# A change to a kernel

A Trainium2 kernel in raw Bass. Each change is traced through the code before it is run; then its result is given, and at the end why.

## The inputs

From the reference program:

~~~python
kernel_name = 'mk_cond_seq_d2_seqx_r2_331cf4'
~~~

The reference program's inputs, by name, type and shape:

~~~text
x: float32 [4, 1024, 512]
cond_1024: float32 [4, 512]
L0_cond_ln_g: float32 [512]
L0_cond_ln_b: float32 [512]
L0_cond_Wg: float32 [512, 512]
L0_cond_bg: float32 [512]
L0_cond_Wb: float32 [512, 512]
L0_cond_bb: float32 [512]
L0_cond_Wqkv: float32 [1536, 512]
L0_cond_bqkv: float32 [1536]
L0_cond_Wp: float32 [512, 512]
L0_cond_bp: float32 [512]
L0_cond_W1: float32 [2048, 512]
L0_cond_b1: float32 [2048]
L0_cond_W2: float32 [512, 2048]
L0_cond_b2: float32 [512]
L1_cond_g1: float32 [512]
L1_cond_w_ada1: float32 [1024, 512]
L1_cond_b_ada1: float32 [1024]
L1_cond_w_qkv: float32 [1536, 512]
L1_cond_b_qkv: float32 [1536]
L1_cond_w_proj: float32 [512, 512]
L1_cond_b_proj: float32 [512]
L1_cond_g2: float32 [512]
L1_cond_w_ada2: float32 [1024, 512]
L1_cond_b_ada2: float32 [1024]
L1_cond_w_fc1: float32 [2048, 512]
L1_cond_b_fc1: float32 [2048]
L1_cond_w_fc2: float32 [512, 2048]
L1_cond_b_fc2: float32 [512]
~~~

## The kernel

This version passes the check below. Parts that the changes do not touch are left out, as marked.

~~~python
from contextlib import ExitStack
from itertools import islice
import concourse.bass as bass
from concourse import mybir
FP32, BF16, F32R = mybir.dt.float32, mybir.dt.bfloat16, mybir.dt.float32r
ALU = mybir.AluOpType
ACT = mybir.ActivationFunctionType
AX = mybir.AxisListType
P = 128
B, T, D = 4, 1024, 512
H, HD = 16, 32
FF = 2048
TT = T // P
KC = D // P
FC = FF // P
HALF = 512
# ... lines 17 to 19 left out
CHUNKS = 16
# ... lines 21 to 32 left out
PIECES = [[(W_AT[name], a, c, *SHAPES[name]) for name in names for _, k, n in [TERNARY[W_AT[name]]]
# ... lines 34 to 39 left out
    def __init__(self, eng, sem, start=0, total=None):
        self.eng, self.sem, self.start, self.total, self.n = eng, sem, start, total, 0
# ... lines 42 to 66 left out
def rows(ap, n):
    return ap.rearrange("(a n) -> a n", a=1).broadcast_to([n, ap.shape[0]])
# ... lines 69 to 71 left out
def prepare(nc, ins, mods, wq, dws):
    Pending.mods, Pending.wq, Pending.dws = mods, wq, dws
    Pending.xq = nc.dram_tensor("xq1", [B, P, TT, D], BF16).ap()
    Pending.dq_row = nc.dram_tensor("dq1_row", [B, T], FP32).ap()
    Pending.dq_col = nc.dram_tensor("dq1_col", [B, P, TT], FP32).ap()
    Pending.w_hi = nc.dram_tensor("w0_hi", [P, 6, T], FP32).ap()
class Attention:
# ... lines 79 to 88 left out
    PER_HALF = 3
# ... lines 90 to 102 left out
    def __init__(self, nc, ctx, sems, name, scale, out_scale, ident, stage, staged, values, tok, ps, prior=None, apart=False):
        sb = lambda n, s, d: ctx.enter_context(nc.sbuf_tensor(name + n, s, d))
        sem = lambda n: sems.new(name + n)
        self.nc, self.scale, self.out_scale, self.ident = nc, scale, out_scale, ident
# ... lines 107 to 190 left out
    def load(self, sp, b, N, row, j):
# ... lines 192 to 196 left out
        for dst, at, src in ((self.q, 0, self.qh), (self.q, 1, self.qh), (self.q, 2, self.ql),
                             (self.k, 0, self.kh), (self.k, 1, self.kl), (self.k, 2, self.kh)):
            sp.dma_start(dst[j][HD * at:HD * at + HD, :].bitcast(FP32),
                         src[r, row, :].bitcast(FP32)).then_inc(self.s_load[j], 16)
# ... lines 201 to 204 left out
    def first_loads(self, sp, b, some=range(3)):
        for j in some:
            self.load(sp, b, H * b + j, 0, j)
    def run_sp(self, sp, b, late, after, extra=None, ready=None):
        if ready:
            ready()
        def head(i, k, N, ok, steps):
            if ok(k + 3):
                self.load(sp, b, N + 3, i + (k + 3) // NJ, (k + 3) % NJ)
            elif ok(k + 2):
                for j in range(NJ):
                    sp.wait_ge(self.s_load[j], self.LD * NQ * (b + 1))
                late()
# ... lines 218 to 229 left out
    def key_tile(self, u, kt):
        return self.p[:, 4 * u + kt // 2, kt % 2 * HALF:(kt % 2 + 1) * HALF]
# ... lines 232 to 284 left out
    def max_chunk(self, pe, N, k, c, round_):
# ... lines 286 to 288 left out
        at = CHUNKS * k + c
        pe.wait_ge(self.s_mxr, CHUNKS * N + c - self.mx_back[at] + 1 + self.MX_CREDIT)
        t, half = c // 2, c % 2
        pe.matmul(self.mx[self.mx_ring[at]], self.q[j][0:96, t * P:(t + 1) * P],
                  self.k[j][0:96, half * HALF:(half + 1) * HALF], start=True, stop=True).then_inc(self.s_mx, 1)
    def m_transpose(self, pe, N, u):
        pe.wait_ge(self.s_mlo, N + 1)
        pe.transpose(self.mt_ps[u], self.mh[:, :].bitcast(FP32), self.ident).then_inc(self.s_mt, 1)
    def scores(self, pe, N, k, s, r, round_):
        u, kt = s // 4, 2 * (s % 4) + r
        n, j = TT * u + kt, k % NJ
        at = CHUNKS * k + n
        pe.wait_ge(self.s_exp, CHUNKS * N + n - self.st_back[at] + 1 + self.EXP_CREDIT)
        if n == 0:
            pe.wait_ge(self.s_m[j], 16 * (round_ + 1))
        pe.matmul(self.st[self.st_ring[at]], self.k[j][0:98, kt * P:(kt + 1) * P],
                  self.q[j][0:98, u * HALF:(u + 1) * HALF], start=True, stop=True).then_inc(self.s_st, 1)
    def values_round(self, pe, E, r):
# ... lines 307 to 316 left out
        for c, (half, kt) in enumerate(self.VALUES[r]):
            rounds = [n for n in range(self.ROUNDS) if self.VALUES[n][c][0] == half]
            at = [j for j in used if j // self.PER_HALF == half]
            tile, weights = ((self.sum[:, self.SUM_AT[at[0]], :], self.ones[:, :]) if kt == self.SUM else
                             (self.key_tile(half % 2, kt), self.weights(E % H + half // 2, kt)))
            mm = pe.matmul(self.ot[half % 2][HD * c:HD * (c + 1), :], weights, tile, start=r == rounds[0], stop=r == rounds[-1])
        mm.then_inc(self.s_pv, 1)
    def out_transpose(self, pe, U, u):
        pe.wait_ge(self.s_ots, U + 1 + 1)
        for t in range(4):
            for c in range(P // HD):
                mm = pe.matmul(self.ot[u][HD * c:HD * (c + 1), t * (HD + 1):(t + 1) * (HD + 1)],
                               self.ots[:, u, t * P + HD * c:t * P + HD * (c + 1)], self.fold[:, u, :], start=True, stop=True)
        mm.then_inc(self.s_otr, 1)
# ... lines 331 to 370 left out
    def exp(self, act, k, N, M, s, r):
# ... lines 372 to 375 left out
        act.activation(self.key_tile(u, kt), self.st[self.st_ring[CHUNKS * k + n]], ACT.Exp, scale=self.scale).then_inc(self.s_exp, 1)
# ... lines 377 to 383 left out
    def warm(self, act, b):
        act.wait_ge(self.s_one, b)
        act.activation(self.one[:, :], self.ident[:, 0:1], ACT.Exp).then_inc(self.s_one, 1)
# ... lines 387 to 454 left out
def layer0(nc, ins, mod, x_in, x_out, ss1, ident, ps):
    ctx, sems = ExitStack(), Semaphores(nc)
    with ctx:
        sb = lambda n, s, d: ctx.enter_context(nc.sbuf_tensor("a_" + n, s, d))
        sem = lambda n: sems.new("a_" + n)
        def shared(name, shape, other, wanted):
            at = -(-nc.sbuf_base // 32) * 32
            return sb(name, shape, FP32), nc.alloc_sbuf_tensor_at("a_" + other, wanted, F32R, offset=at)
        keep = Pending.shared = ExitStack()
        def kept(name, shape, other, wanted):
            at = -(-nc.sbuf_base // 32) * 32
            return keep.enter_context(nc.sbuf_tensor(name, shape, FP32)), nc.alloc_sbuf_tensor_at("a_" + other, wanted, F32R, offset=at)
        Pending.xv, h_lo = kept("xv", [P, TT, D], "h_lo", [P, TT, KC, P])
        Pending.tok, h_hi = kept("tok", [P, TT, D], "h_hi", [P, KC, T])
        xv, tok, h_lo, h_hi = Pending.xv[:, :, :], Pending.tok[:, :, :], h_lo[:, :, :, :], h_hi[:, :, :]
        Pending.stage_at = nc.sbuf_base
        stage = Pending.stage = [keep.enter_context(nc.sbuf_tensor(n, [P, KC, T], F32R)) for n in ("qh", "ql", "kh", "kl")]
        s_hi, s_lo = sem("hi"), sem("lo")
        att = Pending.att = Attention(nc, keep, sems, "a_", 1.0, float(D) ** -0.5, ident, stage, (s_hi, s_lo), xv, tok, ps)
# ... lines 474 to 477 left out
        bqk = sb("bqk", [P, 2 * KC], FP32)
        bv = sb("bv", [P, D], FP32)
# ... lines 480 to 482 left out
        cT = sb("cT", [P, KC, B], FP32)
# ... lines 484 to 494 left out
        late = [t[:, :, :].bitcast(FP32).rearrange("p k t -> p (k t)") for t in stage]
        wp = late[0][:, 0:KC * D].rearrange("p (k n) -> p k n", k=KC)
        mod_r = late[0][:, KC * D:(KC + 2) * D].rearrange("p (i d) -> p i d", i=2)
        bp = late[0][:, (KC + 2) * D:(KC + 3) * D]
        oT = late[1].rearrange("p (k t) -> p k t", k=KC)
        h1 = late[2].rearrange("p (t d) -> p t d", t=TT)
        xn = late[3].rearrange("p (t d) -> p t d", t=TT)
# ... lines 502 to 508 stand in the diff
        rs = [sb(f"rs{i}", [P, TT], FP32) for i in range(2)]
        nm = sb("nm", [P, TT], FP32)
        nmx = sb("nmx", [P, TT], FP32)
        st1 = sb("st1", [P, TT, 6], FP32)
        s_w, s_late = sem("w_in"), sem("late_in")
# ... lines 514 to 518 left out
        s_tr, s_trA, s_trF, s_trG, s_trD = sem("tr"), sem("trA"), sem("trF"), sem("trG"), sem("trD")
        s_nm = sem("nm")
        s_ghi, s_glo, s_ones = sem("w_hi"), sem("w_lo"), sem("ones")
        s_gin, s_gout = [sem(f"w_hi_in{g}") for g in range(5)], [sem(f"w_hi_out{g}") for g in range(5)]
        s_qk, s_next = sem("qk"), sem("next_in")
        s_vp, s_val = sem("vp"), sem("val")
# ... lines 525 to 531 stand in the diff
        s_vw, s_clip, s_tern, s_wout = (sem(n) for n in ("v_weights", "clip", "tern", "wout"))
        s_emb, s_ve, s_mode, s_mte, s_rowse = (sem(n) for n in ("emb", "v_emb", "mod_e", "mod_e_t", "rows_e"))
        s_g1_in, s_sd2, s_v1, s_n1, s_n2 = (sem(n) for n in ("g1_in", "sd2", "v_next", "n1", "n2"))
# ... lines 535 to 538 left out
        UN = 2 * KC
        Y_BANK = (3, 4, 5, 0, 1, 2, 6, 7)
        tail_home = lambda b, t: ps[:, Y_BANK[t], :] if t < 6 or b == B - 1 else xs[:, t, :]
        FRONT_BANK = lambda b: Y_BANK if b else tuple(range(UN))
# ... lines 543 to 545 left out
        T_BANK = (3, 4, 5, 3, 4, 5, 6, 7)
# ... lines 547 to 570 left out
        cut = lambda t, g: t[:, :, 0:2 * D].rearrange("p k (s q c) -> p k s q c", s=2, q=KC)[:, :, :, g, :]
        SD_AT, NORM_AT, LARGEST_AT, SCALE_AT, BITS_AT, DQT_AT, DQROW_AT = 2, 3, 7, 15, 16, 16, 18
        dq_ps = ps[0:TT, 7, P:2 * P]
# ... lines 574 to 587 stand in the diff
        across = lambda name, n=KC, at=0: vT[:, ROW[name] + at:ROW[name] + at + n].rearrange("p (c a) -> p c a", a=1).broadcast_to([P, n, B])
        along = lambda i, n: cs[:, i, :].rearrange("p (a b) -> p a b", a=1).broadcast_to([P, n, B])
        table = lambda t, i: t.rearrange("p (b i k) -> p i k b", b=B, i=2)[:, i, :, :]
        mod_col = lambda b, i, k: mod_p[:, 2 * KC * b + KC * i + k:2 * KC * b + KC * i + k + 1]
        UNITS = [(m, c) for q in range(KC) for c in range(2) for m in (q, KC + q)]
# ... lines 593 to 599 stand in the diff
            for b in range(B):
                batch(b, b == B - 1)
        with nc.Block() as block:
            @block.sync
            def _(sp):
                def front(b):
                    sp.dma_start(xn, x_in[bass.ds(b * T, T), :].rearrange("(t p) d -> p t d", p=P)).then_inc(s_x, 16)
                def weights(b, some):
                    for j in some:
                        i, a, c, k, n = PIECES[b][j]
                        sp.dma_start(piece(b, j).rearrange("p (k n) -> p k n", k=k),
                                     ins["w_" + TERNARY[i][0]][a * P:(a + k) * P, c:c + n].rearrange("(k p) n -> p k n", p=P)).then_inc(s_wl, 16)
# ... lines 612 to 619 left out
                def first(b):
                    for lo, landed in ((0, s_x0), (4, s_x)):
                        sp.dma_start(xn[:, lo:lo + 4, :], x_in[lo * P:(lo + 4) * P, :].rearrange("(t p) d -> p t d", p=P)).then_inc(landed, 16)
                    sp.dma_start(cT[:, :, :], ins["cT"].rearrange("(k p) b -> p k b", p=P)).then_inc(s_ct, 16)
                    for i, (n, landed) in enumerate((("wgT", s_wg), ("wbT", s_wb))):
                        sp.dma_start(wgb[:, i, :, :], ins[n].rearrange("(k p) n -> p k n", p=P)).then_inc(landed, 16)
# ... lines 626 to 634 stand in the diff
                def quantized(b):
                    if b < B - 1:
                        sp.wait_ge(s_wout, 16 * (2 + done(b + 1) - done(1) + 2))
# ... lines 638 to 645 left out
                def batch(b, last):
                    def late():
                        if not last:
                            front(b + 1)
                        sp.wait_ge(s_mout, 16)
                        sp.dma_start(h1, x_in[bass.ds(b * T, T), :].rearrange("(t p) d -> p t d", p=P)).then_inc(s_res, 16)
                        sp.dma_start(wp, ins["wpT"].rearrange("(k p) n -> p k n", p=P)).then_inc(s_late, 16)
                        sp.dma_start(mod_r.rearrange("p i d -> p (i d)"),
                                     mod[bass.ds(b, 1), :, :].rearrange("a i d -> a (i d)").broadcast_to([P, 2 * D])).then_inc(s_late, 16)
                        sp.dma_start(bp, rows(ins["bp"], P)).then_inc(s_late, 16)
# ... lines 656 to 678 left out
                    att.run_sp(sp, b, late, after, ready=ready)
# ... lines 680 to 690 left out
                    sp.dma_start(g1.rearrange("p i d -> p (i d)"), rows(mods[1][b, :, :].rearrange("i d -> (i d)"), P)).then_inc(s_g1_in, 16)
# ... lines 692 to 705 left out
            def _(pool):
# ... lines 707 to 714 left out
                def batch(b, last):
# ... lines 716 to 722 left out
                    if b == 0:
                        pool.wait_ge(s_rowse, 1)
# ... lines 725 to 757 left out
            def _(pe):
                def front(b, some):
                    for n in some:
                        c, k = HALVES[n]
                        if k == 0:
                            pe.wait_ge(s_z, TT * b + 4 * (c + 1))
                        if b == 0 and n == 4:
                            pe.wait_ge(s_mod0, 1)
                            pe.transpose(mod0_ps, mod_p[:, :], ident).then_inc(s_mt0, 1)
                            pe.wait_ge(s_unit, 1)
                            pe.wait_ge(s_cd, 1)
                            pe.matmul(cam_ps, unit[0:B, :], cam[:, 1:1 + B], start=True, stop=True).then_inc(s_cb, 1)
                        if b == 0 and n == 7:
                            pe.wait_ge(s_rows0, 1)
                        if b and n < 6:
                            pe.wait_ge(s_gm, TT * (b - 1) + n + 1)
                        elif b:
                            pe.wait_ge(s_h1, TT * (b - 1) + n + 1)
                        for i in range(4):
                            mm = pe.transpose(ps[:, FRONT_BANK(b)[n], i * P:(i + 1) * P], xn[:, 4 * c + i, k * P:(k + 1) * P], ident)
                        mm.then_inc(s_tr, 1)
                def tokens(b, i):
# ... lines 780 to 788 left out
                    for n in range(4):
                        mm = pe.transpose(ps[:, T_BANK[i], n * P:(n + 1) * P], tok[:, 4 * c + n, k * P:(k + 1) * P], ident)
                    mm.then_inc(s_op, 1)
                def projected(b, t, k):
# ... lines 793 to 804 left out
                    mm = pe.matmul(ps[:, Y_BANK[t], :], oT[:, k, t * P:(t + 1) * P], wp[:, k, :], start=k == 0, stop=k == KC - 1)
                    if k == KC - 1:
                        mm.then_inc(s_y, 1)
                def token_scales(b):
                    pe.wait_ge(s_dq, b + 1)
                    pe.transpose(dq_ps, am1[:, 4, :], ident).then_inc(s_dqt, 1)
# ... lines 811 to 829 stand in the diff
                    def ready(g, i):
                        if b == 0:
                            pe.wait_ge((s_ghi, s_glo)[i], KC + 2 if g == KC else g + 1)
                        elif i == 0:
                            pe.wait_ge(s_gin[g], (32 if g == KC else 16) * b)
                    for v in range(2 * UN + TT):
                        g = min(v // 4, KC)
                        if v in (0, 2):
                            pe.wait_ge(s_trA, UN * b + KC * (v // 2 + 1))
# ... lines 839 to 847 left out
                        for i, (hw, hh) in enumerate(((True, True), (False, True), (True, False))):
# ... lines 849 to 852 left out
                            for k in range(KC):
                                if v < 2 * UN:
                                    m, c = UNITS[v]
                                    lhs = group(g)[:, k, m // KC, :] if hw else w_lo[:, k, m * P:(m + 1) * P]
                                    rhs = h_hi[:, k, c * HALF:(c + 1) * HALF] if hh else h_lo[:, 4 * c:4 * c + 4, k, :]
                                else:
                                    t = v - 2 * UN
                                    lhs = h_hi[:, k, t * P:(t + 1) * P] if hh else h_lo[:, t, k, :]
                                    rhs = value_hi(k // 2)[:, k % 2, :] if hw else w_lo[:, k, 2 * D:3 * D]
                                mm = pe.matmul(ps[:, bank(b, v), :], lhs, rhs, start=(i, k) == (0, 0), stop=(i, k) == (2, KC - 1))
                        mm.then_inc(s_qk if v < 2 * UN else s_vp, 1)
                        if 0 <= v - PRE < att.PRELUDE:
                            att.prelude_pe(pe, b, v - PRE)
                        if v == TOT_AT[b]:
                            for j, (i, _, _, _, _) in enumerate(PIECES[b]):
                                pe.wait_ge(s_wsum, done(b) + j + 1)
                                mm = pe.matmul(total(i), unit[:, :], part[:, b, j:j + 1], start=j == 0 or PIECES[b][j - 1][0] != i,
                                               stop=j + 1 == len(PIECES[b]) or PIECES[b][j + 1][0] != i)
                            mm.then_inc(s_tot, 1)
                        if b == 0 and v == EMB_AT:
                            pe.wait_ge(s_tern, len(PIECES[0]))
                            pe.wait_ge(s_inv, len(STREAMS[0]))
                            for i in range(2):
                                for c in range(2 * KC):
                                    for k in range(KC):
                                        mm = pe.matmul(emb_ps[:, i, c, :],
                                                       ternary(0, 2 * i + k // 2)[:, k % 2 * 2 * D + c * P:k % 2 * 2 * D + (c + 1) * P],
                                                       cqT[:, k, :], start=k == 0, stop=k == KC - 1)
                            mm.then_inc(s_emb, 1)
                        if b == 0 and v == MTE_AT:
                            pe.wait_ge(s_mode, 1)
# ... lines 884 to 890 stand in the diff
                            att.m_transpose(pe, H * b, 1)
                    pe.wait_ge(s_val, TT * (b + 1))
                    def extra(k, s):
                        if (k, s) in TOKENS_AT:
                            tokens(b, TOKENS_AT[k, s])
                        for t, c in PART_AT.get((k, s), ()):
                            projected(b, t, c)
                    att.run_pe(pe, b, extra)
# ... lines 899 to 902 left out
                    for t in range(TT):
                        for c in range(KC - 1 if t < 3 else 0, KC):
                            projected(b, t, c)
                        if not last and t >= 3:
                            front(b + 1, (t - 3,))
                    if not last:
                        front(b + 1, range(5, UN))
# ... lines 910 to 913 left out
            def _(act):
                def roots(b):
                    act.wait_ge(s_var, b + 1)
                    act.activation(sd[0][:, :], mv[0][:, :, 1], ACT.Sqrt, bias=LN_EPS).then_inc(s_sd, 1)
                def modulate(b, some):
                    for n in some:
                        c, k = HALVES[n]
                        to, at = h_hi[:, k, c * HALF:(c + 1) * HALF], ps[:, FRONT_BANK(b)[n], :]
                        if n in EXACT(b):
                            act.wait_ge(s_trG, exacts(b, n) + 1)
                            act.activation(to, at, ACT.Copy).then_inc(s_trA, 1)
                            continue
                        act.wait_ge(s_tr, UN * b + n + 1)
                        act.activation(to, at, ACT.Identity,
                                       bias=mod_col(b, 1, k), scale=mod_col(b, 0, k)).then_inc(s_trA, 1)
                        act.activation(at, at, ACT.Identity,
                                       bias=mod_col(b, 1, k), scale=mod_col(b, 0, k)).then_inc(s_trF, 1)
# ... lines 931 to 945 left out
                    act.activation(att.ots[:, t % 2, :], xs[:, t, :], ACT.Square, accum_out=ss1[:, bass.ds(TT * b + t, 1)]).then_inc(s_ss, 1)
                def root(b):
                    act.wait_ge(s_ss, TT * (b + 1) + 1)
# ... lines 949 to 958 stand in the diff
                def batch(b, last):
                    def unit_work(v):
                        if v in SUM_AT[b]:
# ... lines 962 to 964 left out
                        if v in ROUND_AT[b]:
# ... lines 966 to 971 left out
                            act.activation(piece(b, j), piece(b, j), ACT.Identity, bias=MAGIC, scale=inv[:, i:i + 1]).then_inc(s_wr, 1)
# ... lines 973 to 976 left out
                    for v, (m, c) in enumerate(UNITS):
# ... lines 978 to 980 left out
                        hi = stage[0] if m < KC else stage[2]
                        act.activation(hi[:, m % KC, c * HALF:(c + 1) * HALF], ps[:, bank(b, v), :], ACT.Identity,
                                       bias=bqk[:, m:m + 1]).then_inc(s_hi, 1)
# ... lines 984 to 998 left out
                    def normalize(t):
                        act.wait_ge(s_nmx, b + 1)
                        act.activation(xn[:, t, :], xn[:, t, :], ACT.Identity, bias=nmx[:, t:t + 1], scale=rs[0][:, t:t + 1]).then_inc(s_z, 1)
# ... lines 1002 to 1004 left out
                    for i in range(EARLY, len(TOKENS)):
                        k, c = TOKENS[i]
                        act.wait_ge(s_op, len(TOKENS) * b + i + 1)
                        act.activation(oT[:, k, c * HALF:(c + 1) * HALF], ps[:, T_BANK[i], :], ACT.Copy).then_inc(s_opA, 1)
                    for t in range(TT + 5 if last else TT + 1):
# ... lines 1010 to 1012 left out
                        if 1 <= t <= TT:
                            act.wait_ge(s_nm, TT * b + t)
                            act.activation(tail_home(b, t - 1), h1[:, t - 1, :], ACT.Identity, bias=nm[:, t - 1:t], scale=rs[1][:, t - 1:t]).then_inc(s_zt, 1)
                        if t < TT:
                            act.wait_ge(s_var1, TT * b + t + 1)
                            act.activation(sd[1][:, t:t + 1], mv[1][:, t, 1:2], ACT.Sqrt, bias=LN_EPS).then_inc(s_sd1, 1)
                        if 3 <= t < (TT + 3 if last else TT):
# ... lines 1020 to 1022 left out
                            if last:
                                act.wait_ge(s_ss, TT * b + t - 2 + 1)
                                act.activation(r1[:, 0, t - 3:t - 2], ss1[:, TT * b + t - 3:TT * b + t - 2], ACT.Sqrt, bias=RMS_EPS, scale=1.0 / D).then_inc(s_sd2, 1)
                        if last and t >= 4 and t - 4 < TT:
                            act.wait_ge(s_rr, t - 3)
                            act.activation(ps[:, Y_BANK[t - 4], :], xs[:, t - 4, :], ACT.Copy, scale=r1[:, 1, t - 4:t - 3]).then_inc(s_xr, 1)
                        if not last and 4 <= t:
                            modulate(b + 1, (t - 4,))
# ... lines 1031 to 1033 left out
                    if not last:
                        modulate(b + 1, range(5, UN))
# ... lines 1036 to 1045 left out
            def _(dve):
# ... lines 1047 to 1065 left out
                def exact(b, n):
                    k, at = HALVES[n][1], ps[:, FRONT_BANK(b)[n], :]
                    dve.wait_ge(s_tr, UN * b + n + 1)
                    dve.tensor_scalar(at, at, mod_col(b, 0, k), mod_col(b, 1, k), ALU.mult, ALU.add).then_inc(s_trG, 1)
                def rest(b, n):
                    c, k = HALVES[n]
                    dve.wait_ge(s_trA, UN * b + n + 1)
                    if n not in EXACT(b):
                        dve.wait_ge(s_trF, UN * b + n + 1 - exacts(b, n))
                    dve.tensor_tensor(h_lo[:, 4 * c:4 * c + 4, k, :], ps[:, FRONT_BANK(b)[n], :].rearrange("p (t c) -> p t c", c=P),
                                      h_hi[:, k, c * HALF:(c + 1) * HALF].rearrange("p (t c) -> p t c", c=P),
                                      ALU.subtract).then_inc(s_trD, 1)
                def modulate(b, half):
                    for k in range(KC):
                        if half == 0:
                            exact(b, KC + k)
                        rest(b, KC * half + k)
                def split(g):
# ... lines 1084 to 1086 left out
                        return
                    for i in range(2):
                        dve.wait_ge(s_ghi, KC + i + 1)
# ... lines 1090 to 1098 stand in the diff
                    dve.tensor_scalar(cam[:, 1:1 + B], ident[0:B, 0:B], cam[:, 0:1], None, ALU.mult).then_inc(s_cd, 1)
                    dve.wait_ge(s_vt_ps, 1)
                    ch.mark(dve.tensor_copy(vT[:, :], vec_ps))
# ... lines 1102 to 1107 left out
                def condition_bits(ch):
# ... lines 1109 to 1114 left out
                    ch.mark(dve.tensor_tensor(emb[:, 0, 0:KC, :], cT[:, :, :], along(2, KC), ALU.mult))
                    ch.wait()
                    ch.mark(dve.tensor_scalar(emb[:, 0, KC:2 * KC, :], emb[:, 0, 0:KC, :], MAGIC, None, ALU.add))
                    ch.wait()
# ... lines 1119 to 1125 stand in the diff
                    ch.wait()
                    ch.mark(dve.tensor_tensor(table(mod_p[:, :], 0), gam, across("ln_g"), ALU.mult))
                    ch.mark(dve.tensor_tensor(gam, gam, across("ln_b"), ALU.mult))
# ... lines 1129 to 1180 left out
                def first(b):
# ... lines 1182 to 1185 left out
                    dve.wait_ge(s_x0, 16)
                    for t in range(TT):
                        if t == 4:
                            dve.wait_ge(s_x, 16)
                        stats(ch, t)
                    aggregate(ch)
# ... lines 1192 to 1204 stand in the diff
                            m, c = UNITS[v]
                            dve.wait_ge(s_hi, 2 * UN * b + v + 1)
                            hi, lo = stage[0:2] if m < KC else stage[2:4]
                            cols = slice(c * HALF, (c + 1) * HALF)
                            dve.scalar_tensor_tensor(lo[:, m % KC, cols], ps[:, bank(b, v), :], bqk[:, m:m + 1],
                                                     hi[:, m % KC, cols], ALU.add, ALU.subtract).then_inc(s_lo, 1)
                        else:
                            t = v - 2 * UN
                            dve.wait_ge(s_vp, TT * b + t + 1)
                            dve.tensor_tensor(xv[:, t, :], ps[:, bank(b, v), :], bv[:, :], ALU.add).then_inc(s_val, 1)
# ... lines 1215 to 1244 left out
                        if v in TERN_AT[b]:
                            n = TERN_AT[b].index(v)
# ... lines 1247 to 1255 left out
                        if b == 0 and v == MODE_AT:
                            embeddings()
                        if b == 0 and v == ROWSE_AT:
                            dve.wait_ge(s_mte, 1)
                            dve.wait_ge(s_mout, 16)
                            dve.tensor_copy(mod_t[:, :], mode_ps).then_inc(s_rowse, 1)
# ... lines 1262 to 1270 left out
                    def extra(k, s):
                        if (k, s) in COPIED_AT:
# ... lines 1273 to 1275 left out
                            dve.tensor_copy(oT[:, n, c * HALF:(c + 1) * HALF], ps[:, T_BANK[i], :]).then_inc(s_opD, 1)
# ... lines 1277 to 1330 left out
def layer1a(nc, ins, mod, wq, dws, x_in, x_out, ss1, ss2, ident, identb, ps):
    ctx, sems = ExitStack(), Semaphores(nc)
    with ctx:
        sb = lambda n, s, d: ctx.enter_context(nc.sbuf_tensor("b_" + n, s, d))
        sem = lambda n: sems.new("b_" + n)
        xv, tok, stage, w, wp = Pending.xv, Pending.tok, Pending.stage, Pending.w, Pending.wp
        s_hi, s_lo = sem("hi"), sem("lo")
        att = Attention(nc, ctx, sems, "b_", float(HD) ** -0.5, 1.0, ident, stage, (s_hi, s_lo), xv, tok, ps, Pending.att, apart=True)
        loaded = sb("loaded", [P, KC, 4 * D], BF16)
        xqT = sb("xqT", [P, KC, T], BF16)
        bqk = sb("bqk", [P, 2 * KC], FP32)
# ... lines 1342 to 1347 left out
        late = [t[:, :, :].bitcast(FP32).rearrange("p k t -> p (k t)") for t in stage]
        xq = late[2][:, 0:2 * T].bitcast(BF16).rearrange("p (t d) -> p t d", t=TT)
        xq = [xq[:, t, :] for t in range(TT)]
        bp = late[2][:, 3 * T:3 * T + D]
        s_w, s_late, s_bv = sem("bqk_in"), sem("late_in"), sem("bv_in")
# ... lines 1353 to 1357 left out
        UN = 4 * KC
# ... lines 1359 to 1366 left out
        at = lambda name, shape, dtype, offset: nc.alloc_sbuf_tensor_at("b_" + name, shape, dtype, offset=offset)
        next_w1 = Pending.w1 = at("next_w1", [P, KC, FF], BF16, Pending.stage_at)
        next_w2 = Pending.w2 = at("next_w2", [P, FC, D], BF16, Pending.stage_at + 2 * KC * FF)
        next_mod = Pending.mod_r = at("next_mod", [P, B, 2, D], FP32, Pending.stage_at + 2 * KC * FF + 2 * FC * D)
        next_x = Pending.x = at("next_x", [P, B * TT, D], FP32, Pending.stage_at + 2 * KC * FF + 2 * FC * D + 4 * B * 2 * D)
        next_b1 = Pending.b1 = at("next_b1", [P, FF], FP32, Pending.own_at)
        next_b2 = Pending.b2 = at("next_b2", [P, D], FP32, Pending.own_at + 4 * FF)
        bv = late[2][:, 3 * T + D:3 * T + 2 * D]
        tokq = [att.vx[1][:, :, :].rearrange("p t d -> p (t d)").bitcast(BF16)] + [halves[:, t, 0, :] for t in range(TT - 1)]
        xres = att.p[:, 4:8, :].rearrange("p a (h n) -> p (a h) n", h=2)
        def qf(v):
            if v < EARLY:
                return late[v % 4 // 2][:, 3 * T + v % 2 * HALF:3 * T + (v % 2 + 1) * HALF]
            return att.p[:, (v - EARLY) // 2, v % 2 * HALF:(v % 2 + 1) * HALF]
# ... lines 1381 to 1388 left out
        def parts(v):
            m, c = UNITS[v]
            return [x[:, m % KC, c * HALF:(c + 1) * HALF] for x in (stage[0:2] if m < KC else stage[2:4])]
# ... lines 1392 to 1407 left out
        MT, MROW = 9, 11
# ... lines 1409 to 1419 left out
        with nc.Block() as block:
            @block.sync
            def _(sp):
                def front(b):
                    if b:
                        sp.dma_start(late[2][:, 0:2 * T].bitcast(BF16), Pending.xq[bass.ds(b, 1), :, :, :].rearrange("a p t d -> p (a t d)")).then_inc(s_x, 16)
                    sp.dma_start(dqr[:, :], Pending.dq_row[bass.ds(b, 1), :].broadcast_to([P, T])).then_inc(s_dqr, 16)
                    sp.dma_start(dqc[:, :], Pending.dq_col[bass.ds(b, 1), :, :].rearrange("a p t -> p (a t)")).then_inc(s_dqr, 16)
                def attend(b, last):
                    def late_load():
                        sp.dma_start(bp, rows(ins["b_proj"], P)).then_inc(s_late, 16)
                        if not last:
                            sp.dma_start(bv, rows(ins["b_v"], P)).then_inc(s_bv, 16)
                    def after():
                        if last:
                            sp.wait_ge(KINDS["V"][1], TT * B)
                            sp.wait_ge(s_store, 16 * TT + 16)
                            for dst, src in ((next_x[:, 0:TT, :], x_out[0:T, :].rearrange("(t p) d -> p t d", p=P)),
                                             (next_mod[:, 0, :, :].rearrange("p i d -> p (i d)"),
                                              rows(Pending.mods[2][0, :, :].rearrange("i d -> (i d)"), P)),
                                             (next_w1[:, :, :], wq["fc1"]), (next_b1[:, :], rows(ins["b_fc1"], P)),
                                             (next_b2[:, :], rows(ins["b_fc2"], P))):
                                sp.dma_start(dst, src).then_inc(s_next, 16)
                    def extra(n):
                        if n == 5 and not last:
                            for j in range(NJ):
                                sp.wait_ge(att.s_load[j], att.LD * (NQ * b + 2))
                            front(b + 1)
# ... lines 1448 to 1468 left out
                front(0)
                sp.dma_start(bqk[:, :], ins["b_qk"]).then_inc(s_w, 16)
                sp.dma_start(bv, rows(ins["b_v"], P)).then_inc(s_bv, 16)
# ... lines 1472 to 1476 left out
            def _(pool):
# ... lines 1478 to 1480 left out
                def work(order, nxt, tail):
                    def biases(some):
                        pool.wait_ge(s_bv, 16 * (nxt + 1))
                        for t in some:
                            pool.wait_ge(s_vs, TT * nxt + t + 1)
                            pool.tensor_tensor(xv[:, t, :], xv[:, t, :], bv, ALU.add).then_inc(s_val, 1)
                    def rest(v):
                        pool.wait_ge(s_whole, (UN - EARLY) * nxt + v - EARLY + 1)
                        hi, lo = parts(v)
                        pool.tensor_tensor(lo, qf(v), hi.bitcast(FP32), ALU.subtract).then_inc(s_lo, 1)
# ... lines 1491 to 1508 left out
                pool.wait_ge(s_w, 16)
                rounds(pool, attend, work)
            @block.tensor
            def _(pe):
                att.credits_pe(pe)
                def product(kind, n, out, nxt, tail):
                    if kind in "XT":
                        src = tokq if kind == "T" else xq if nxt else first_xq
                        if kind == "X" and n == 0 and nxt:
                            pe.wait_ge(s_x, 16 * nxt)
                        for t in range(TT):
                            if kind == "T" and n == 0:
                                pe.wait_ge(s_q, TT * tail + t + 1)
                            mm = pe.transpose(out.bitcast(BF16)[:, t * P:(t + 1) * P], src[t][:, n * P:(n + 1) * P], identb)
                    else:
                        if n == 0:
                            pe.wait_ge(KINDS["T" if kind == "Y" else "X"][2], KC * ((tail if kind == "Y" else nxt) + 1))
                        for k in range(KC):
                            if kind == "QK":
                                m, c = UNITS[n]
                                lhs, rhs = w[:, k, m * P:(m + 1) * P], xqT[:, k, c * HALF:(c + 1) * HALF]
# ... lines 1530 to 1533 left out
                            mm = pe.matmul(out, lhs, rhs, start=k == 0, stop=k == KC - 1)
# ... lines 1535 to 1570 left out
            def _(act):
# ... lines 1572 to 1577 left out
                def transposed(kind, n, out, nxt, tail):
                    act.wait_ge(KINDS[kind][1], count(kind, n, nxt, tail))
                    if kind == "X":
                        dst, src = xqT[:, n, :], out.bitcast(BF16)
                    else:
                        dst, src = tokqT[:, n, :, :], out.bitcast(BF16).rearrange("p (t c) -> p t c", t=TT)
# ... lines 1584 to 1641 left out
            def _(dve):
# ... lines 1643 to 1673 left out
                def low(v, nxt):
                    dve.wait_ge(s_hi, UN * nxt + v + 1)
                    hi, lo = parts(v)
# ... lines 1677 to 1726 left out
def layer1b(nc, ins, mod, wq, dws, x_in, out, ss2, identb, ps):
# ... lines 1728 to 1732 left out
    with ctx:
        sb = lambda n, s, d: ctx.enter_context(nc.sbuf_tensor("c_" + n, s, d))
        sem = lambda n: sems.new("c_" + n)
# ... lines 1736 to 1772 left out
        with nc.Block() as block:
# ... lines 1774 to 1795 left out
            def _(pool):
# ... lines 1797 to 1799 left out
                def modulate(n, r):
                    pool.wait_ge(s_xn, n + 1)
                    pool.tensor_tensor(tk[:, r % 2, :], tk[:, r % 2, :], mt(n, 0), ALU.mult).then_inc(s_xm, 1)
# ... lines 1803 to 1805 left out
                def bias(n, r):
# ... lines 1807 to 1809 left out
            def _(pe):
                def x_transpose(n, r):
                    pe.wait_ge(s_q[0], n + 1)
                    pe.wait_ge(s_xtc, n + 1)
                    for k in range(KC):
                        mm = pe.transpose(xt_ps[:, k * P:(k + 1) * P], xq[:, r % 2, k * P:(k + 1) * P], identb)
                    mm.then_inc(s_xt, 1)
                def fc1(quarters):
                    def stage(n, r):
                        for j in quarters:
# ... lines 1820 to 1823 left out
                            for k in range(KC):
                                mm = pe.matmul(f1[:, j, :], xqT[:, r % 2, k, :], w1[:, k, j * HALF:(j + 1) * HALF],
# ... lines 1826 to 1828 left out
                def fc2(c):
                    def stage(n, r):
# ... lines 1831 to 1833 left out
                        for k in range(8 * c, 8 * c + 8):
                            mm = pe.matmul(f2, hT[:, r % 2, k, :], w2[:, k, :], start=k == 0, stop=k == FC - 1)
# ... lines 1836 to 1937 left out
def build(nc, ins, x_in, x_out):
    ctx = ExitStack()
    with ctx:
# ... lines 1941 to 1944 left out
        ident = ctx.enter_context(nc.sbuf_tensor("ident", [P, P], FP32))
        identb = ctx.enter_context(nc.sbuf_tensor("identb", [P, P], BF16))
# ... lines 1947 to 1960 left out
        ps = ctx.enter_context(nc.psum_tensor("ps", [P, 8, HALF], FP32))
# ... lines 1962 to 1964 left out
def kernel(**inputs):
# ... lines 1966 to 1984 left out
    ins = {n: nc.dram_tensor("in_" + n, v.shape, mybir.dt.from_np(v.dtype), kind="ExternalInput").ap()
# ... lines 1986 to 1990 left out
~~~

## The check

Each version is built for the chip and then run in the instruction-level simulator with its race detector on. The run must end, and the outputs must be finite and agree with the reference within bounds. A version can fail by a data race, a semaphore race, a deadlock, NaN or inf, wrong values, a read of memory that it has not written, or a refusal by the build. The simulator fills memory that was never written with NaN and refuses most reads of bytes that still belong to an earlier tile.

## Change 1, to the kernel above

~~~diff
--- before.py
+++ after.py
@@ -502,7 +502,6 @@
         wgb = late[0].rearrange("p (i k n) -> p i k n", i=2, k=KC)
         c4 = late[1][0:B, 0:D]
         vrow = late[1][0:ROWS, D:D + P]
-        gb_rows = late[1][0:B, 2 * D:4 * D].rearrange("b (i d) -> b i d", i=2)
         st = sb("st", [P, TT, 6], FP32)
         mv = [sb(f"mv{i}", [P, TT, 2], FP32) for i in range(2)]
         sd = [sb(f"sd{i}", [P, TT], FP32) for i in range(2)]
@@ -525,7 +524,7 @@
         s_op, s_opA, s_opD = sem("op"), sem("opA"), sem("opD")
         s_y, s_xb, s_h1 = sem("y"), sem("xb"), sem("h1")
         s_var1, s_sd1, s_zt, s_hb, s_x1, s_ss = (sem(n) for n in ("var1", "sd1_ok", "zt", "hb", "x1", "ss_ok"))
-        s_x0, s_ct, s_gbc, s_gbt = (sem(n) for n in ("x_in_half", "cT_in", "gb_rows", "gb_t"))
+        s_x0, s_ct, s_w0 = (sem(n) for n in ("x_in_half", "cT_in", "w_in_first"))
         s_small, s_wg, s_wb, s_unit, s_cd, s_cb, s_vt_ps = (sem(n) for n in ("small", "wg_in", "wb_in", "unit_ok", "cd", "cb", "vec_t"))
         s_gb, s_mod0, s_mt0, s_rows0, s_pro = (sem(n) for n in ("gb", "mod0", "mod0_t", "rows0", "v_pro"))
         s_mout, s_wl, s_wsum, s_tot, s_inv, s_wr = (sem(n) for n in ("mout", "wl", "wsum", "tot", "inv_ok", "wr"))
@@ -574,14 +573,13 @@
         OUTS = 16 * (TT + 2)
         SUM_AT = ((4, 5, 6, 7), (None, None, 3, 4), (None, None, 3, 4), (None, None, 3, 4))
         ROUND_AT = ((10, 11, 12, 13),) + ((8, 9, 17, 18),) * 3
-        TERN_AT = ((11, 12, 13, 14),) + ((10, 12, 19, 21),) * 3
+        TERN_AT = ((11, 13, 15, 17),) + ((10, 12, 19, 21),) * 3
         TOT_AT, INV_AT = (8, 6, 6, 6), (9, 6, 6, 6)
-        EMB_AT, MODE_AT, MTE_AT, ROWSE_AT = 15, 16, 17, 18
+        EMB_AT, MODE_AT, MTE_AT, ROWSE_AT = 18, 19, 20, 21
         total = lambda i: ps[:, 7, 448 + i:449 + i]
         emb_ps = ps[:, 7, 0:4 * B * KC].rearrange("p (i c b) -> p i c b", i=2, b=B)
         mode_ps = ps[0:4 * B * KC, 7, P:2 * P]
         vec_ps = ps[:, 7, 2 * P:2 * P + ROWS]
-        gb_row_ps = ps[0:B, 5:7, :]
         gb_ps = ps[:, 4, P:P + 2 * KC * B].rearrange("p (i c b) -> p i c b", i=2, b=B)
         cam_ps = ps[:, 7, P:P + B]
         mod0_ps = ps[0:2 * B * KC, 7, 0:P]
@@ -593,7 +591,7 @@
         BANKS = (0, 1, 2, 6)
         bank = lambda b, v: Y_BANK[v] if b and v < 4 else ((1, 2, 6, 0) if b else BANKS)[v % 4]
         PRE = 8
-        MT = 20
+        MT = (22, 20)
         HALVES = [(c, k) for c in range(2) for k in range(KC)]
         def batches(eng, front, batch):
             front(0)
@@ -626,9 +624,13 @@
                     sp.dma_start(c4, ins["c"]).then_inc(s_small, 16)
                     for name, n in VECTORS:
                         sp.dma_start(vrow[ROW[name]:ROW[name] + n, :], ins[name].rearrange("(k p) -> k p", p=P)).then_inc(s_small, 16)
-                    for dst, src in ((w[:, :, :], ins["wqkvT"].rearrange("(k p) n -> p k n", p=P)),
-                                     (bqk[:, :], ins["bqk"]), (bv[:, :], rows(ins["bv"], P))):
-                        sp.dma_start(dst, src).then_inc(s_w, 16)
+                    wt = ins["wqkvT"].rearrange("(k p) n -> p k n", p=P)
+                    for m in (0, KC):
+                        sp.dma_start(w[:, :, m * P:(m + 1) * P], wt[:, :, m * P:(m + 1) * P]).then_inc(s_w0, 16)
+                    sp.dma_start(bqk[:, :], ins["bqk"]).then_inc(s_w, 16)
+                    for lo, hi in ((P, D), (D + P, 3 * D)):
+                        sp.dma_start(w[:, :, lo:hi], wt[:, :, lo:hi]).then_inc(s_w, 16)
+                    sp.dma_start(bv[:, :], rows(ins["bv"], P)).then_inc(s_w, 16)
                     weights(0, range(4))
                     sp.wait_ge(s_rows0, 1)
                     sp.dma_start(mod.rearrange("b i (k p) -> (b i k) p", p=P), mod_t[0:2 * B * KC, :]).then_inc(s_mout, 16)
@@ -811,19 +813,16 @@
                 def first(b):
                     pe.wait_ge(s_ct, 16)
                     for i, landed in enumerate((s_wg, s_wb)):
+                        if i == 1:
+                            front(0, range(KC))
                         pe.wait_ge(landed, 16)
-                        for k in range(KC):
-                            mm = pe.matmul(gb_row_ps[:, i, :], cT[:, k, :], wgb[:, i, k, :], start=k == 0, stop=k == KC - 1)
+                        for c in range(KC):
+                            for k in range(KC):
+                                mm = pe.matmul(gb_ps[:, i, c, :], wgb[:, i, k, c * P:(c + 1) * P], cT[:, k, :], start=k == 0, stop=k == KC - 1)
                         mm.then_inc(s_gb, 1)
                     pe.wait_ge(s_small, 16 * (1 + len(VECTORS)))
                     pe.transpose(vec_ps, vrow, ident[0:ROWS, 0:ROWS]).then_inc(s_vt_ps, 1)
-                    for i in range(2):
-                        pe.wait_ge(s_gbc, i + 1)
-                        for c in range(KC):
-                            mm = pe.transpose(gb_ps[:, i, c, :], gb_rows[:, i, c * P:(c + 1) * P], ident[0:B, 0:B])
-                    mm.then_inc(s_gbt, 1)
-                    front(0, range(UN))
-                    pe.wait_ge(s_w, 16 * 3)
+                    front(0, range(KC, UN))
                     pe.wait_ge(att.s_set, att.SET)
                     att.credits_pe(pe)
                 def batch(b, last):
@@ -884,7 +883,7 @@
                             pe.transpose(mode_ps, mod_e[:, :], ident).then_inc(s_mte, 1)
                         if b and v == DQT_AT:
                             token_scales(b - 1)
-                        if v == MT:
+                        if v == MT[b > 0]:
                             pe.wait_ge(s_rowse, 1)
                             if b:
                                 pe.wait_ge(s_dqrow, b)
@@ -949,10 +948,18 @@
                     act.activation(r1[:, 0, :], ss1[:, TT * b:TT * (b + 1)], ACT.Sqrt, bias=RMS_EPS, scale=1.0 / D).then_inc(s_sd2, 1)
                 def first(b):
                     roots(0)
-                    act.wait_ge(s_w, 16 * 3)
+                    act.wait_ge(s_w0, 16 * 2)
                     split(0)
                     act.wait_ge(s_mod0, 1)
-                    modulate(0, range(UN))
+                    for n in range(KC):
+                        act.wait_ge(s_tr, n + 1)
+                        act.activation(h_hi[:, n, 0:HALF], ps[:, FRONT_BANK(0)[n], :], ACT.Identity,
+                                       bias=mod_col(0, 1, n), scale=mod_col(0, 0, n)).then_inc(s_trA, 1)
+                    for n in range(KC):
+                        at = ps[:, FRONT_BANK(0)[n], :]
+                        act.activation(at, at, ACT.Identity, bias=mod_col(0, 1, n), scale=mod_col(0, 0, n)).then_inc(s_trF, 1)
+                    modulate(0, range(KC, UN))
+                    act.wait_ge(s_w, 16 * 4)
                     att.credits_act(act)
                 def rounded(b, t):
                     act.activation(buf(b)[:, t, :], buf(b)[:, t, :], ACT.Identity, bias=MAGIC, scale=am1[:, 3, t:t + 1]).then_inc(s_rnd1, 1)
@@ -1090,9 +1097,6 @@
                         dve.tensor_tensor(w_lo[:, 2 * i:2 * i + 2, 2 * D:3 * D], w[:, 2 * i:2 * i + 2, 2 * D:3 * D], value_hi(i),
                                           ALU.subtract).then_inc(s_glo, 1)
                 def vectors(ch):
-                    for i in range(2):
-                        dve.wait_ge(s_gb, i + 1)
-                        dve.tensor_copy(gb_rows[:, i, :], gb_row_ps[:, i, :]).then_inc(s_gbc, 1)
                     dve.wait_ge(s_small, 16 * (1 + len(VECTORS)))
                     ch.mark(dve.tensor_reduce(cam[:, 0:1], c4, AX.X, ALU.max, apply_absolute_value=True))
                     ch.wait()
@@ -1119,7 +1123,7 @@
                     ch.mark(dve.tensor_scalar(cqT[:, :, :], emb[:, 0, KC:2 * KC, :], MAGIC, None, ALU.subtract))
                 def style(ch):
                     ch.wait()
-                    dve.wait_ge(s_gbt, 1)
+                    dve.wait_ge(s_gb, 2)
                     gam, bet = emb[:, 1, 0:KC, :], emb[:, 1, KC:2 * KC, :]
                     ch.mark(dve.tensor_tensor(gam, gb_ps[:, 0, :, :], across("bg"), ALU.add))
                     ch.mark(dve.tensor_tensor(bet, gb_ps[:, 1, :, :], across("bb"), ALU.add))
@@ -1192,13 +1196,14 @@
                     normalize(ch, 0)
                     vectors(chp)
                     style(chp)
-                    dve.wait_ge(s_w, 16 * 3)
+                    dve.wait_ge(s_w0, 16 * 2)
                     split(0)
                     conditions(chp)
                     rows0()
                     modulate(0, 0)
                     modulate(0, 1)
                     condition_bits(chp)
+                    dve.wait_ge(s_w, 16 * 4)
                 def batch(b, last):
                     for v in range(2 * UN + TT):
                         if v < 2 * UN:
~~~

### Trace

1. Hunks in order.
 - `gb_rows` (a view in late[1]) is removed.
 - Semaphores `s_gbc` and `s_gbt` go, `s_w0` arrives.
 - `TERN_AT[0]` becomes (11, 13, 15, 17); EMB/MODE/MTE/ROWSE become 18/19/20/21; `gb_row_ps` (banks 5 and 6) goes.
 - `MT` becomes (22, 20).
 - SP: the `w` load is cut in four, two pieces on `s_w0` and two on `s_w` with `bqk` and `bv`.
 - PE `first`: the `gb` product is written straight to `gb_ps` (bank 4); `front(0)` is split in two; the `s_w` wait goes.
 - PE uses `MT[b > 0]`.
 - ACT `first`: `s_w0` wait, banks 0-3 in two loops, `s_w` wait moved to the end.
 - DVE: the `gb_rows` copies go, `style` waits `s_gb` 2, `s_w0` wait before `split(0)`, `s_w` wait at the end.

2. Removed names. `gb_rows` and `gb_row_ps` were used by the DVE copies, the PE matmuls and the PE transposes; all three are removed in the diff. `s_gbc` and `s_gbt` lose their increments and waits together. The semaphore count falls by one.

3. The new product. `pe.matmul(gb_ps[:, i, c, :], wgb[:, i, k, c * P:(c + 1) * P], cT[:, k, :], ...)`: stationary [128, 128], moving [128, 4], both FP32, output [128, 4] FP32 in PSUM. The result is out[m, b] = sum over d of wg[d, cP+m] * c[d, b], which is the layout that the old transposes of `gb_rows` produced. `gb_ps` occupies columns 128 to 159 of bank 4, 32 columns, one bank. The operands are written by DMA, waited with `s_ct` 16, `s_wg` 16 and `s_wb` 16.

4. Does `start` in one group damage another in bank 4? By the Trainium skill's PSUM page, a first matmul clears bits over the whole bank but not data. Each (i, c) group runs k = 0..3 before the next starts, so no group is open when bits are cleared. The transposes interleaved between i = 0 and i = 1 go to `FRONT_BANK(0)[0..3]` = banks 0 to 3. The sums are kept.

5. `s_gb` counts. It rises once per i, to 2. DVE waits `s_gb` 2 before reading both halves. PE then writes `vec_ps` in bank 7, not bank 4. Its next write to bank 4 is front n = 4, behind `pe.wait_ge(s_mod0, 1)`. That signal's line is left out, but `mod_p` is built in `style` from `gam` and `bet`, which are the reads of bank 4, so the overwrite follows them.

6. Can the early `front(0, range(KC))` block for ever? At n = 0 it waits `s_z` 4. DVE runs `normalize(ch, 0)` before `vectors(chp)`, and the statistics need only the x loads and ACT's `roots(0)`, which is ACT's first act. Nothing printed on that path needs PE. DVE then waits `s_vt_ps`, which PE sends after `s_wb` and `s_small`. SP issues all of those loads before its first printed wait in `first`, `s_rows0`. At n = 4 PE waits `s_z` 8, `s_mod0`, `s_unit`, `s_cd`; DVE sends `s_cd` in `vectors`, before its wait for `s_vt_ps`. At n = 7 PE waits `s_rows0`, sent by DVE before `modulate`. The chain runs forward.

7. Bank 7 during this. PE writes `vec_ps` at columns 256 up; DVE copies it to `vT` and `style` uses `vT` before `s_mod0`. PE then writes `mod0_ps` and `cam_ps`. DVE runs `conditions`, then `rows0`; their bodies are left out and their order is unchanged. n = 7's transposes still follow `s_rows0`.

8. `w` pieces. `m` in (0, KC) gives columns 0:128 and 512:640. The rest is 128:512 and 640:1536. Together they cover 0:1536 once. Group g in `cut` is columns s*512 + g*128, so group 0 is exactly the two pieces on `s_w0`. ACT and DVE wait 32, the total of both DMAs, which the Trainium skill's DMA page requires: two DMAs sharing a semaphore may fill partial counts, but not the total. `s_w` gets `bqk`, two slices and `bv`: 64 = 16 * 4, which both new waits ask for.

9. Reads before `s_w`. `split(0)` reads group 0, provided that its left-out body is per group, as `group(g)` and the wait of g + 1 on PE suggest. `bqk` is first read by ACT and DVE in `batch`, after the waits at the end of `first`; `bv` likewise in the DVE batch. PE lost its wait, but reads `group(g)` and `w_lo` behind `s_ghi` and `s_glo`, and never `w` itself in the printed lines. A left-out reader of `s_w` cannot be seen.

10. ACT's two loops. First loop: n = 0..3 wait `s_tr` 1..4, read banks 0..3 into `h_hi`, `s_trA` 1..4. Second loop rewrites the banks in place, `s_trF` 1..4. `modulate(0, range(4, 8))` follows; DVE calls `exact(b, KC + k)` for n = 4..7 and never for 0..3, so EXACT(0) is the second half and `s_trA` goes on to 8. DVE `rest(0, k)` waits `s_trA` k+1 and `s_trF` k+1, so it reads bank k only after its in-place write. ACT meanwhile is in bank k+1 or later. At k = 0, DVE's `exact(0, 4)` is in bank 4 where only PE wrote, behind `s_tr` 5. ACT's read of a bank precedes its own write to it in program order, with no wait between, as in `modulate` before the change, in the version that passes. Does ACT need DVE there? Only for `s_trG`, which waits for `rest` behind signals ACT has already sent.

11. The moved embedding steps. The loop has 16 + 8 = 24 steps. DVE converts pieces at v = 11, 13, 15, 17, so `s_tern` is 4 after v = 17. PE at v = 18 waits 4; DVE at v = 17 needs `s_vp` from PE's v = 17, already issued. ACT's rounding at 10..13 is unchanged and within its 16 units. DVE at v = 19 embeds after `s_emb` of PE's v = 18; PE at v = 20 waits `s_mode`; DVE at v = 21 waits `s_mte`; PE at v = 22 waits `s_rowse`. Each wait points to an earlier step. PE's matmul at v = 22 reuses the bank of v = 18, which DVE has drained before v = 21.

12. Does bank 7 meet something new in v = 18..21? Products use banks 0, 1, 2, 6. `m_transpose` waits `s_rowse` and now stands at 22, after 21. `prelude_pe` steps 10 to 13 overlap the embedding now, where 7 to 10 did; `mx_ring` and `PRELUDE` are left out, so their banks cannot be checked. The wait for `s_rowse` before `m_transpose` suggests that attention first enters bank 7 there. A later `m_transpose` delays `s_mt`; its reader is left out too. A DVE reader at v = 21 after the row copy would still be served, since PE's v = 22 needs only v = 18 drained.

13. Weighing. No printed line gives a race, a wrong count or a cycle. The riskiest new access is the bank 4 accumulation followed by front n = 4 into the same bank, closed by `pe.wait_ge(s_mod0, 1)`. The remaining doubt lies in the left-out users of bank 7, `MT` and `s_w`. The forecast is a pass.

Verdict before the run: it passes the check (chance of passing: 82 in 100).

### Result

The version passed the check. It also gave the right result on a Trainium2 chip.

## Why change 1 passed

A near version failed with a data race:

~~~text
PsumBankConflict: PSUM bank conflict (core 0): DVE READ(ps) and the earlier Activation READ(ps) both use PSUM bank 7, partitions 0-31, and nothing orders them: the earlier instruction is Activation instruction #44 and engine DVE is only synchronized with Activation instructions through #43.
Prior Instruction I-14176 : ACT Activation wait:S[a_mt]>=2 out=[dt.float32r@a_mrow0_set:[[128, 16], [1, 128]]] in=[dt.float32@ps_set+3840:[[4096, 16], [1, 128]], 0, 1, 0] func=ActivationFunctionType.Copy  update:S[a_mrow_ok]++1
[cut]
~~~

From that version to this one:

~~~diff
--- before.py
+++ after.py
@@ -592,5 +592,5 @@
         bank = lambda b, v: Y_BANK[v] if b and v < 4 else ((1, 2, 6, 0) if b else BANKS)[v % 4]
         PRE = 8
-        MT = 20
+        MT = (22, 20)
         HALVES = [(c, k) for c in range(2) for k in range(KC)]
         def batches(eng, front, batch):
@@ -884,11 +884,10 @@
                         if b and v == DQT_AT:
                             token_scales(b - 1)
-                        if v == MT:
+                        if v == MT[b > 0]:
+                            pe.wait_ge(s_rowse, 1)
                             if b:
                                 pe.wait_ge(s_dqrow, b)
                             att.m_transpose(pe, H * b, 1)
                     pe.wait_ge(s_val, TT * (b + 1))
-                    if b == 0:
-                        pe.wait_ge(s_rowse, 1)
                     def extra(k, s):
                         if (k, s) in TOKENS_AT:
~~~

The fragile place is PSUM bank 7 in the first batch. The change moves `EMB_AT, MODE_AT, MTE_AT, ROWSE_AT` to 18, 19, 20, 21, so DVE reads `mode_ps` in bank 7 at its step 21. `att.m_transpose(pe, H * b, 1)` leads to an ACT copy out of the same bank. The message shows that copy: it waits `S[a_mt]>=2` and reads `ps_set+3840`, which is bank 7, column 256.

The near version had `MT = 20` and its `pe.wait_ge(s_rowse, 1)` only after the step loop. The transpose could then be sent before DVE's copy of `mode_ps` had finished, and the checker reported a DVE read and ACT instruction #44 in bank 7 with no order. The DVE read is likely `dve.tensor_copy(mod_t[:, :], mode_ps)`. Two reads conflict too, by the message and the Trainium skill's PSUM page.

The passing version waits `s_rowse` immediately before the transpose, so DVE's copy comes before PE, and PE before ACT. A first-batch `MT` later than 20, here 22, is needed as well: at step 20 that wait would hold PE, while DVE at step 21 waits for `s_vp` from PE's step 21. That deadlock follows from the code (not run).

The trace in hindsight. The forecast was right. Step 11 decided it, by walking the chain 18 to 22 up to "PE at v = 22 waits `s_rowse`", and step 12 saw that this wait guards attention's entry into bank 7. Step 13 ranked bank 4 as riskiest; the near run shows bank 7 as a place that did break. Steps 5, 7, 9, 10 and 12 rested on left-out lines: the sender of `s_mod0`, the bodies of `conditions` and `rows0`, the body of `split`, the set `EXACT(0)`, and the banks of the prelude. The pass settles for the simulator the open doubts about bank 7, `MT` and other readers of `s_w`.

To carry over. When steps that use a shared PSUM bank are moved later in a software pipeline, check that the next user on another engine still waits for the last of them, and that the wait stands after every step its signal needs.
